# A change to a kernel

A Trainium2 kernel in raw Bass. Each change is traced through the code before it is run; then its result is given, and at the end why.

## The inputs

From the reference program:

~~~python
kernel_name = 'mk_hybrid_d1_jaxref_r8_e1bbb4'
~~~

The reference program's inputs, by name, type and shape:

~~~text
L0_attn_a_x: float32 [4, 512, 128]
L0_attn_a_Wq: float32 [128, 128]
L0_attn_a_bq: float32 [128]
L0_attn_a_Wk: float32 [128, 128]
L0_attn_a_bk: float32 [128]
L0_attn_a_Wv: float32 [128, 128]
L0_attn_a_bv: float32 [128]
L0_attn_a_Wo: float32 [128, 128]
L0_attn_a_bo: float32 [128]
L0_attn_b_Wqkv_w: float32 [3072, 128]
L0_attn_b_Wqkv_b: float32 [3072]
L0_attn_b_Wo_w: float32 [128, 1024]
L0_attn_b_Wo_b: float32 [128]
L0_attn_b_ghost: float32 [16]
L0_ffn_W_r: float32 [128, 128]
L0_ffn_W_k: float32 [128, 128]
L0_ffn_W_v: float32 [128, 128]
L0_ffn_mu_r: float32 [128]
L0_ffn_mu_k: float32 [128]
~~~

## The kernel

This version passes the check below. Parts that the changes do not touch are left out, as marked.

~~~python
from contextlib import ExitStack
import concourse.bass as bass
from concourse import mybir
F32 = mybir.dt.float32
F32R = mybir.dt.float32r
BF16 = mybir.dt.bfloat16
ALU = mybir.AluOpType
ACT = mybir.ActivationFunctionType
AX_X = mybir.AxisListType.X
P = 128
B = 4
S = 512
TILES = S // P
EPS = 1e-5
FLOAT_MAX = 3.0e38
HEADS = 16
HD_A = P // HEADS
GROUP = 4
GROUPS = HEADS // GROUP
BLK = GROUP * HD_A
SCALE_A = HD_A ** -0.5
STEPS = B * GROUPS
SEGS = 8
# ... lines 24 to 27 left out
HD_B = 64
PAIRS = HEADS // 2
SCALE_B = HD_B ** -0.5
CAUSAL = TILES * (TILES + 1) // 2 * P
ROW_AT = [P * i * (i + 1) // 2 for i in range(TILES + 1)]
SQ = 32
QUADS = P // SQ
SLOTS = 13
RUN = 2 * SLOTS * SQ
BLOCKS_IN = 16 * QUADS * QUADS
def nth(b, per, n):
    return max(b * per + n, 0)
LN_ORDER = [(0, b) for b in range(B)] + [(1, 0), (1, 1), (2, 0), (1, 2), (2, 1), (1, 3), (2, 2), (3, 0), (2, 3), (3, 1)] \
    + [(3, 2), (3, 3)]
LN_AT = {key: n for n, key in enumerate(LN_ORDER)}
class Chip:
# ... lines 44 to 47 left out
    def sems(self, *names):
        return [self.ctx.enter_context(self.nc.semaphore(n)) for n in names]
def memory(c):
    c.ps = c.ctx.enter_context(c.nc.psum_tensor("ps", [P, 8, 512], F32))
    c.x_res = c.sb("x_res", [P, B * TILES, P])
    c.ident = c.sb("ident", [P, P])
# ... lines 54 to 58 left out
    c.zero = c.sb("zero", [P, 1])
    c.minus_one = c.sb("minus_one", [P, 1])
    c.ln_carry = c.sb("ln_carry", [P, 1])
# ... lines 62 to 78 left out
    c.ghost = c.sb("ghost", [P, HEADS])
# ... lines 80 to 83 left out
    c.stats = c.sb("stats", [P, TILES, 6])
    c.mean_var = c.sb("mean_var", [P, TILES, 2])
# ... lines 86 to 99 left out
    c.a_tok = c.sb("a_tok", [P, TILES, P])
    c.a_chan = c.sb("a_chan", [P, S])
    c.xt = c.sb("xt", [P, S + 1])
    c.v_b = c.sb("v_b", [P, TILES, HEADS * HD_B])
    c.neg_max_b = c.sb("neg_max_b", [P, HEADS, TILES])
    c.sum_b = c.sb("sum_b", [P, HEADS, TILES])
    c.den_b = c.sb("den_b", [P, 2, TILES])
    c.inv_b = c.sb("inv_b", [P, 4, 2, TILES])
def semaphores(c):
    c.x0_loaded, c.ident_loaded, c.bias_loaded, c.bva_loaded = c.sems(
        "x0_loaded", "ident_loaded", "bias_loaded", "bva_loaded")
    c.ka_loaded, c.qa_loaded, c.va_loaded, c.x_loaded, c.boa_loaded, c.woa_loaded = c.sems(
        "ka_loaded", "qa_loaded", "va_loaded", "x_loaded", "boa_loaded", "woa_loaded")
    c.wb_loaded, c.later_loaded, c.out_stored = c.sems("wb_loaded", "later_loaded", "out_stored")
    c.ident_high, = c.sems("ident_high")
    c.w_hi, c.w_lo, c.set_const, c.wb_scaled, c.wb_high, c.wb_low = c.sems(
        "w_hi", "w_lo", "set_const", "wb_scaled", "wb_high", "wb_low")
    c.ln_stats, c.ln_mean, c.ln_eps, c.ln_rstd, c.ln_xn, c.ln_turned = c.sems(
        "ln_stats", "ln_mean", "ln_eps", "ln_rstd", "ln_xn", "ln_turned")
    c.xn_hi_ok, c.xn_lo_ok, c.x_bias = c.sems(
        "xn_hi_ok", "xn_lo_ok", "x_bias")
    c.n_ps, c.n_free, c.t_ps, c.t_free, c.oa_ps, c.oa_sb, c.oa_inv = c.sems(
        "n_ps", "n_free", "t_ps", "t_free", "oa_ps", "oa_sb", "oa_inv")
    c.ka_low, c.ka_ok, c.qa_low, c.qa_ok, c.m_hi, c.m_lo = c.sems(
        "ka_low", "ka_ok", "qa_low", "qa_ok", "m_hi", "m_lo")
    c.vb_ps, c.vb_ok, c.qb_ps, c.qb_hi, c.qb_lo, c.kb_ps = c.sems(
        "vb_ps", "vb_ok", "qb_ps", "qb_hi", "qb_lo", "kb_ps")
    c.kb_hi, c.kb_lo, c.s_ps, c.s_max, c.s_exp = c.sems(
        "kb_hi", "kb_lo", "s_ps", "s_max", "s_exp")
# ... lines 129 to 134 stand in the diff
    c.xt_ok, c.dx_ok, c.xr_ok, c.xk_ok, c.r_ps, c.k_ps = c.sems(
        "xt_ok", "dx_ok", "xr_ok", "xk_ok", "r_ps", "k_ps")
    c.r_tanh, c.k_relu, c.kact_ok, c.v_ps, c.gated_ok, c.f_added = c.sems(
        "r_tanh", "k_relu", "kact_ok", "v_ps", "gated_ok", "f_added")
def raw_weights(c):
# ... lines 140 to 143 left out
def first_loads_sync(c, sp, d):
    raw_ka, raw_qa, raw_va = raw_weights(c)
    sp.dma_start(c.x_res[:, 0:TILES, :], d["x"][0].rearrange("(t p) d -> p t d", p=P)).then_inc(c.x0_loaded, 16)
    sp.dma_start(raw_ka, d["wka"]).then_inc(c.ka_loaded, 16)
    sp.dma_start(raw_qa, d["wqa"]).then_inc(c.qa_loaded, 16)
    sp.dma_start(raw_va, d["wva"]).then_inc(c.va_loaded, 16)
    sp.dma_start(c.bva[:], d["bva"].partition_broadcast(P)).then_inc(c.bva_loaded, 16)
    sp.dma_start(c.boa[:], d["boa"].partition_broadcast(P)).then_inc(c.boa_loaded, 16)
    sp.dma_start(c.woa[:], d["woa"]).then_inc(c.woa_loaded, 16)
    for b in range(1, B):
        sp.dma_start(c.x_res[:, b * TILES:(b + 1) * TILES, :],
                     d["x"][b].rearrange("(t p) d -> p t d", p=P)).then_inc(c.x_loaded, 16)
def first_loads_scalar(c, act, d):
    act.dma_start(c.ident[:], d["ident"]).then_inc(c.ident_loaded, 16)
    for dst, src in ((c.bka[:], d["bka"]), (c.low_mask[:], d["low_mask"]), (c.bqa[:], d["bqa"])):
        act.dma_start(dst, src).then_inc(c.bias_loaded, 16)
def set_constants(c, pool):
    pool.memset(c.minus_half[:], -0.5).then_inc(c.set_const, 1)
    pool.memset(c.eps[:], EPS).then_inc(c.set_const, 1)
    pool.memset(c.zero[:], 0.0).then_inc(c.set_const, 1)
# ... lines 164 to 173 left out
def later_loads(c, sp, d):
    n = 0
    for dst, src in ((c.v_b[:].rearrange("p t n -> p (t n)")[:, 0:3 * HEADS * HD_B], d["wb"]),
                     (c.causal_mask[:, S - P:S], d["causal"]), (c.bqkb[:], d["bqkb"])):
        sp.dma_start(dst, src).then_inc(c.wb_loaded, 16)
    for dst, src in ((c.wr[:], d["wr"]), (c.wk[:], d["wk"]), (c.wv[:], d["wv"]), (c.mu[:], d["mu"]),
# ... lines 180 to 182 left out
        sp.dma_start(dst, src).then_inc(c.later_loaded, 16)
        n += 16
    sp.wait_ge(c.later_loaded, n)
def scale_later_weights(c, pool):
# ... lines 187 to 190 left out
    pool.tensor_scalar(raw[:, 0:n_q], raw[:, 0:n_q], SCALE_B, None, ALU.mult).then_inc(c.wb_scaled, 1)
    pool.tensor_scalar(c.bqkb[:, 0, :], c.bqkb[:, 0, :], SCALE_B, None, ALU.mult).then_inc(c.wb_scaled, 1)
    pool.memset(c.causal_mask[:, 0:S - P], 0.0).then_inc(c.wb_scaled, 1)
# ... lines 194 to 202 left out
def ln_statistics(c, dve, l, b):
    k = LN_AT[(l, b)]
    for t in range(TILES):
        dve.bn_stats(c.stats[:, t, :], c.x_res[:, bass.ds(b * TILES + t, 1), :]
                     .rearrange("p a d -> p (a d)")).then_inc(c.ln_stats, 1)
    dve.wait_ge(c.ln_eps, k)
    dve.wait_ge(c.ln_stats, nth(k, TILES, TILES))
    if k > 0:
        dve.wait_ge(c.ln_xn, TILES * k)
    dve.memset(c.ln_carry[:], 0.0)
    for t in range(TILES):
        dve.bn_aggr(c.mean_var[:, t, :], c.stats[:, t, :]).then_inc(c.ln_mean, 1)
def ln_normalise(c, dve, l, b):
# ... lines 216 to 218 left out
    for t in range(TILES):
        dve.tensor_scalar(c.xn[:, t, :], c.x_res[:, bass.ds(b * TILES + t, 1), :]
                          .rearrange("p a d -> p (a d)"), c.mean_var[:, t, 0:1], c.rstd[:, t:t + 1],
                          ALU.subtract, ALU.mult).then_inc(c.ln_xn, 1)
def ln_pool(c, pool, l, b):
    k = LN_AT[(l, b)]
    pool.wait_ge(c.ln_mean, nth(k, TILES, TILES))
    pool.tensor_tensor(c.var_eps[:], c.mean_var[:, :, 1], c.eps[:], ALU.add).then_inc(c.ln_eps, 1)
    pool.wait_ge(c.ln_eps, k + 1)
    pool.wait_ge(c.ln_xn, nth(k, TILES, 0))
    pool.tensor_tensor(c.rstd[:], c.var_eps[:], c.minus_half[:], ALU.pow).then_inc(c.ln_rstd, 1)
def ln_tensor(c, pe, l, b, bank):
    k = LN_AT[(l, b)]
    for t in range(TILES):
        pe.wait_ge(c.ln_xn, nth(k, TILES, t + 1))
        mm = pe.transpose(c.ps[:, bank, t * P:(t + 1) * P], c.xn[:, t, :], c.ident[:])
    mm.then_inc(c.ln_turned, 1)
# ... lines 236 to 240 left out
def add_bias(c, pool, l, b, bias):
    pool.wait_ge(c.ln_xn, TILES * (LN_AT[(l, b)] + 1))
    x_b = c.x_res[:, bass.ds(b * TILES, TILES), :]
    pool.tensor_tensor(x_b, x_b, bias[:].rearrange("p (a d) -> p a d", a=1).broadcast_to([P, TILES, P]),
                       ALU.add).then_inc(c.x_bias, 1)
class Mixing:
    def __init__(self, c, f, b):
        self.c, self.b, self.l, self.k = c, b, 2 * f + 1, f * B + b
        self.f, self.ln = f, LN_AT[(2 * f + 1, b)]
        if self.k < 2:
            flat, first = c.probs[:].rearrange("p s n -> p (s n)"), 10 * CAUSAL
        else:
            flat, first = c.v_a[:].rearrange("p b t h d -> p (b t h d)"), 0
        self.dx, self.xr, self.xk, self.gated, self.relu_k, self.k_act, self.tanh_r = \
            [flat[:, first + n * S:first + (n + 1) * S] for n in range(7)]
    def turn_input(self, pe, bank):
        pe.wait_ge(self.c.r_tanh, self.k)
        ln_tensor(self.c, pe, self.l, self.b, bank)
    def keys(self, pe, bank):
        c, k = self.c, self.k
        pe.wait_ge(c.gated_ok, k)
        pe.wait_ge(c.xk_ok, k + 1)
        pe.matmul(c.ps[:, bank, :], c.wk[:], self.xk, start=True, stop=True).then_inc(c.k_ps, 1)
    def receptance(self, pe, bank, shared=False):
        c, k = self.c, self.k
        pe.wait_ge(c.xt_ok, k + 1)
        pe.wait_ge(c.xr_ok, k + 1)
        if shared:
            pe.wait_ge(c.kact_ok, k + 1)
        for t in range(TILES):
            tok = slice(t * P, (t + 1) * P)
            mm = pe.matmul(c.ps[:, bank, tok], self.xr[:, tok], c.wr[:], start=True, stop=True)
        mm.then_inc(c.r_ps, 1)
    def values(self, pe, bank, shared=False):
        c, k = self.c, self.k
        pe.wait_ge(c.kact_ok, k + 1)
        if shared:
            pe.wait_ge(c.r_tanh, k + 1)
        for t in range(TILES):
            tok = slice(t * P, (t + 1) * P)
            mm = pe.matmul(c.ps[:, bank, tok], self.k_act[:, tok], c.wv[:], start=True, stop=True)
        mm.then_inc(c.v_ps, 1)
    def statistics(self, dve):
        if self.f == 0:
            dve.wait_ge(self.c.n_free, n_done("W", self.b))
        else:
            dve.wait_ge(self.c.b_added, self.b + 1)
        ln_statistics(self.c, dve, self.l, self.b)
    def normalise(self, engine):
        ln_normalise(self.c, engine, self.l, self.b)
    def reciprocal(self, pool):
        ln_pool(self.c, pool, self.l, self.b)
# ... lines 293 to 306 left out
    def rectified(self, dve, bank):
# ... lines 308 to 310 left out
        dve.tensor_scalar(self.relu_k, c.ps[:, bank, :], 0.0, None, ALU.max).then_inc(c.k_relu, 1)
    def squared(self, engine):
# ... lines 313 to 315 left out
        engine.tensor_tensor(self.k_act, self.relu_k, self.relu_k, ALU.mult).then_inc(c.kact_ok, 1)
    def rectify(self, act, bank):
        c, k = self.c, self.k
        act.wait_ge(c.k_ps, k + 1)
        act.wait_ge(c.kact_ok, k)
        act.activation(self.relu_k, c.ps[:, bank, :], ACT.Relu).then_inc(c.k_relu, 1)
# ... lines 322 to 326 left out
    def gate(self, dve, bank):
        c, k = self.c, self.k
        dve.wait_ge(c.r_tanh, k + 1)
        dve.wait_ge(c.v_ps, k + 1)
        dve.wait_ge(c.f_added, k)
        dve.scalar_tensor_tensor(out=self.gated, in0=self.tanh_r, scalar=1.0, in1=c.ps[:, bank, :],
                                 op0=ALU.add, op1=ALU.mult).then_inc(c.gated_ok, 1)
    def add(self, dve):
        c, k = self.c, self.k
        dve.wait_ge(c.gated_ok, k + 1)
        x_b = c.x_res[:, self.b * TILES:(self.b + 1) * TILES, :]
        dve.scalar_tensor_tensor(out=x_b, in0=self.gated.rearrange("p (t d) -> p t d", t=TILES),
                                 scalar=0.5, in1=x_b, op0=ALU.mult, op1=ALU.add).then_inc(c.f_added, 1)
    def keep_input(self, act, bank):
        c, k = self.c, self.k
        act.wait_ge(c.ln_turned, self.ln + 1)
        act.wait_ge(c.xr_ok, k)
        act.activation(c.xt[:, 1:S + 1], c.ps[:, bank, :], ACT.Copy).then_inc(c.xt_ok, 1)
    def receive(self, act, bank):
        c, k = self.c, self.k
        act.wait_ge(c.r_ps, k + 1)
        act.wait_ge(c.gated_ok, k)
        act.activation(self.tanh_r, c.ps[:, bank, :], ACT.Tanh, scale=0.5).then_inc(c.r_tanh, 1)
    def store(self, sp, out):
        sp.wait_ge(self.c.f_added, self.k + 1)
        sp.dma_start(out[self.b].rearrange("(t p) d -> p t d", p=P),
                     self.c.x_res[:, self.b * TILES:(self.b + 1) * TILES, :]).then_inc(self.c.out_stored, 16)
# ... lines 354 to 392 left out
def attention(c, d, out):
    nc, ps = c.nc, c.ps
    LAST = STEPS - 1
    ALL = B * PAIRS
    UNITS_OF_PAIR = 2 * TILES
    flat = c.probs[:].rearrange("p s n -> p (s n)")
    mix = [Mixing(c, f, b) for f in range(2) for b in range(B)]
# ... lines 400 to 415 left out
    def turned_of(s, i):
# ... lines 417 to 419 left out
        at = n % SEGS
# ... lines 421 to 423 left out
    def p_rows(i):
        return flat[:, 0:2 * CAUSAL].rearrange("p (a n) -> p a n", a=2)[:, :, ROW_AT[i]:ROW_AT[i + 1]]
    def squares(n):
        at = 2 * CAUSAL + (n % 2) * QUADS * RUN
        return flat[:, at:at + QUADS * RUN].rearrange("p (g r) -> p g r", g=QUADS)
    def turned(n):
        if n % 3 == 2:
            wide = c.q_stack[:].rearrange("p s n -> p (s n)").bitcast(F32)
            return wide[:, 0:QUADS * RUN].rearrange("p (g r) -> p g r", g=QUADS)
        at = 2 * CAUSAL + (2 + n % 3) * QUADS * RUN
        return flat[:, at:at + QUADS * RUN].rearrange("p (g r) -> p g r", g=QUADS)
    def blocks_in(n):
        return c.odd_in if n % 2 else c.even_in
    def out_at(n):
        return c.a_chan[:] if n % 2 else c.o_sb[:]
    inv_chan = c.pre[:, 1, :]
    def exchange(engine, n, g, parts=range(4)):
        engine.wait_ge(c.squares_ok, UNITS_OF_PAIR * (n + 1))
        wait(engine, c.ob_ps, n - 2)
        for h in parts:
            engine.dma_start(turned(n)[SQ * h:SQ * (h + 1), g, :], squares(n)[SQ * g:SQ * (g + 1), h, :])\
                  .then_inc(blocks_in(n), 16)
    VALUE_STEPS = (0, 1, 2, 4)
    OUT_STEP = 3
    def values_before(n):
        b, p = divmod(n, PAIRS)
        return 2 * TILES * b + 2 * sum(1 for v in VALUE_STEPS if v < p)
# ... lines 451 to 458 stand in the diff
        return v % TILES, v % (2 * TILES) // TILES
    def wait(engine, sem, count):
        if count > 0:
            engine.wait_ge(sem, count)
    with nc.Block() as block:
        @block.tensor
        def _(pe):
            def n_slot(*key):
                if key in N_LAST:
                    pe.wait_ge(c.n_free, N_AT[key])
                elif N_AT[key] >= 3:
                    pe.wait_ge(c.n_free, N_AT[key] - 2)
                return ps[:, n_bank(key), :]
            def t_slot(*key):
                if T_AT[key] >= 4:
# ... lines 474 to 476 left out
                    elif before[0] == "F":
                        pe.wait_ge(c.xt_ok, 1)
# ... lines 479 to 490 left out
            def project_values(b):
                out = n_slot("V", b)
                for t in range(TILES):
                    tok = slice(t * P, (t + 1) * P)
                    mm = three_passes(pe, out[:, tok], (c.xn_hi[:, tok], c.xn_lo[:, tok]), (c.wva_hi[:], c.wva_lo[:]))
                mm.then_inc(c.n_ps, 1)
            def turn_input(b):
                t_slot("LN", b)
                ln_tensor(c, pe, 0, b, t_bank(("LN", b)))
            def segment(s, i):
                turned = turned_of(s, i)
                for a in range(2):
# ... lines 503 to 510 left out
                    if turned is not None:
                        n, g, j, kt = turned
# ... lines 513 to 517 left out
            def turn_maxima(g):
# ... lines 519 to 521 left out
                for qt in range(TILES):
                    mm = pe.matmul(out[:, qt * P:(qt + 1) * P],
                                   c.max_cols[:, qt, :, :].rearrange("p j r -> p (j r)"), c.ident_r[:],
                                   start=False, stop=qt == TILES - 1)
                mm.then_inc(c.t_ps, 1)
            def times_values(g, kt):
# ... lines 528 to 532 left out
                pe.wait_ge(c.t_free, t_done("T", SEGS * g + 2 * kt + 1, 1))
                for j in range(GROUP):
                    mm = pe.matmul(ps[BLK * j:BLK * (j + 1), 7, :],
                                   c.v_a[:, b % 2, kt, GROUP * (g % GROUPS) + j, :], probs(j, kt),
                                   start=(kt == 0), stop=(kt == TILES - 1))
                mm.then_inc(c.oa_ps, 1)
            def turn_output(g):
                pe.wait_ge(c.oa_sb, g + 1)
                out = n_slot("O", g)
                for qt in range(TILES):
                    mm = pe.transpose(out[:, qt * P:(qt + 1) * P], c.o_sb[:, qt * P:(qt + 1) * P], c.ident[:])
                mm.then_inc(c.n_ps, 1)
            def turn_batch(b):
                pe.wait_ge(c.n_free, n_done("O", GROUPS * b + GROUPS - 1))
                out = ps[:, t_bank(("A", b)), :] if b == B - 1 else t_slot("A", b)
                for t in range(TILES):
                    mm = pe.transpose(out[:, t * P:(t + 1) * P], c.a_tok[:, t, :], c.ident[:])
                mm.then_inc(c.t_ps, 1)
            def output_product(b):
                pe.wait_ge(c.t_free, t_done("A", b))
                out = n_slot("W", b)
                for t in range(TILES):
                    mm = pe.matmul(out[:, t * P:(t + 1) * P], c.a_chan[:, t * P:(t + 1) * P], c.woa[:],
                                   start=True, stop=True)
                mm.then_inc(c.n_ps, 1)
# ... lines 558 to 594 left out
            def project_b(n, which, bank, done):
                col = which * HEADS * HD_B + (n % PAIRS) * P
                three_passes(pe, ps[:, bank, :], (c.wb_hi[:, col:col + P], c.wb_lo[:, col:col + P]),
                             (c.xn_hi[:], c.xn_lo[:])).then_inc(done, 1)
            def scores(n, i):
                w = (i + 1) * P
                q = slice(i * P, (i + 1) * P)
# ... lines 602 to 604 left out
                wait(pe, c.s_exp, UNITS_OF_PAIR * n + 2 * i - 2)
                for q_part, k_part in ((0, 2), (1, 2), (0, 3)):
                    for a in range(2):
                        rows = slice(HD_B * a, HD_B * (a + 1))
                        mm = pe.matmul(ps[:, 2 * (i % 2) + a, 0:w], part(n, q_part)[rows, q],
                                       part(n, k_part)[rows, 0:w],
                                       start=(q_part, k_part) == (0, 2), stop=(q_part, k_part) == (0, 3))
                mm.then_inc(c.s_ps, 1)
# ... lines 613 to 634 stand in the diff
                        h = (2 * n + a) % HEADS
                        first = (a * SLOTS + 4 * kt) * SQ
                        rows = slice(HD_B * a, HD_B * (a + 1))
                        out = ps[rows, 6, :].rearrange("p (g n) -> p g n", g=QUADS)[:, :, kt * SQ:P]
                        mm = pe.matmul(out, c.v_b[:, kt, h * HD_B:(h + 1) * HD_B],
                                       turned(n)[:, :, first:first + P - kt * SQ],
                                       start=(kt == 0), stop=(kt == TILES - 1))
                if kts[-1] == TILES - 1:
                    mm.then_inc(c.ob_ps, 1)
            def project_values_b(n, v):
                t, half = value_tile(v)
                tok = slice(t * P, (t + 1) * P)
                col = 2 * HEADS * HD_B + half * S
# ... lines 648 to 651 left out
                three_passes(pe, ps[:, value_bank(v), :], (c.xn_hi[:, tok], c.xn_lo[:, tok]),
                             (c.wb_hi[:, col:col + S], c.wb_lo[:, col:col + S])).then_inc(c.vb_ps, 1)
            def output_product_b(n):
                b, p = divmod(n, PAIRS)
                pe.wait_ge(c.o_normal, n + 1)
                if p == 0:
                    wait(pe, c.b_added, b)
                    pe.matmul(ps[:, 4, :], c.causal_mask[0:SQ, 0:P], c.causal_mask[0:SQ, :], start=True, stop=False)
                for t in range(TILES):
# ... lines 661 to 667 stand in the diff
                b, p = divmod(n, PAIRS)
                wait(pe, c.vb_ok, values_before(n))
                if p == PAIRS - 1:
                    pe.wait_ge(c.xn_lo_ok, B + b + 2)
                project_b(n + 1, 0, 7, c.qb_ps)
                m = mix[2 + (n - 1) // PAIRS]
                if p == 4:
                    pe.wait_ge(c.xt_ok, m.k + 1)
# ... lines 676 to 679 left out
                if p == 0 and n > 0:
                    pe.wait_ge(c.gated_ok, m.k + 1)
                project_b(n + 1, 1, 5, c.kb_ps)
            def last_steps():
# ... lines 684 to 725 left out
                pe.wait_ge(c.gated_ok, 2)
                pe.wait_ge(c.r_tanh, 2)
            def step_b(n):
# ... lines 729 to 746 left out
                else:
                    wait(pe, c.kb_lo, min(n + 2, ALL))
# ... lines 749 to 762 left out
                if n >= 4:
                    output_product_b(n - 4)
                if n >= 3:
                    turn_reciprocals(n - 3)
# ... lines 767 to 769 left out
            turn_input(0)
# ... lines 771 to 777 left out
            pe.wait_ge(c.woa_loaded, 16)
            pe.wait_ge(c.set_const, 8)
            pe.wait_ge(c.ident_high, 1)
            for s in range(STEPS):
                step(s)
# ... lines 783 to 806 stand in the diff
                j, qt = scores_of(s, i)
                if i == 0 and s >= 2:
                    dve.wait_ge(c.m_lo, s - 1)
                for a in range(2):
                    dve.wait_ge(c.n_ps, n_done("N", s, i, a))
                    dve.tensor_reduce(c.neg_max[:, s % 2, j + a, qt:qt + 1], ps[:, n_bank(("N", s, i, a)), :], AX_X,
                                      ALU.max, negate=True).then_inc(c.n_free, 1)
            def divide(g):
                at = BLK * (g % GROUPS)
                o = ps[:, n_bank(("O", g)), :].rearrange("p (t j d) -> p t j d", t=TILES, j=GROUP)
                dve.wait_ge(c.n_ps, n_done("O", g))
                dve.reciprocal(c.inv_a[:], o[:, :, :, HD_A]).then_inc(c.oa_inv, 1)
# ... lines 819 to 821 left out
                dve.tensor_tensor(c.a_tok[:, :, at:at + BLK].rearrange("p t (j d) -> p t j d", j=GROUP),
                                  o[:, :, :, 0:HD_A],
                                  c.inv_a[:].rearrange("p t (j a) -> p t j a", a=1)
                                  .broadcast_to([P, TILES, GROUP, HD_A]), ALU.mult).then_inc(c.n_free, 1)
            def keep_values(b):
# ... lines 827 to 829 left out
                dve.tensor_tensor(c.v_a[:, b % 2, :, :, 0:HD_A],
                                  ps[:, n_bank(("V", b)), :].rearrange("p (t h d) -> p t h d", t=TILES, h=HEADS),
                                  c.bva[:].rearrange("p (a h d) -> p a h d", a=1, h=HEADS)
                                  .broadcast_to([P, TILES, HEADS, HD_A]), ALU.add).then_inc(c.n_free, 1)
            def add_output(b):
                dve.wait_ge(c.n_ps, n_done("W", b))
                dve.wait_ge(c.x_bias, b + 1)
# ... lines 837 to 843 left out
            def stack_first_q():
                dve.wait_ge(c.t_free, t_done("Q", 0))
                dve.tensor_scalar(q_low(0), c.pre[:, 1, :], c.low_mask[:, 1:2], None, ALU.mult).then_inc(c.qa_low, 1)
# ... lines 847 to 867 left out
            def low(n, which, hi_ready, done, bank=7):
                dve.wait_ge(hi_ready, n + 1)
                dve.scalar_tensor_tensor(out=part(n, 2 * which + 1), in0=ps[:, bank, :],
                                         scalar=c.bqkb[:, which, n % PAIRS:n % PAIRS + 1],
                                         in1=part(n, 2 * which).bitcast(F32),
                                         op0=ALU.add, op1=ALU.subtract).then_inc(done, 1)
            def maxima_b(n, i):
                w = (i + 1) * P
                dve.wait_ge(c.s_ps, TILES * n + i + 1)
                if i == 0:
                    wait(dve, c.s_exp, UNITS_OF_PAIR * (n - PAIRS + 1))
                for a in range(2):
                    h = (2 * n + a) % HEADS
                    s = ps[:, 2 * (i % 2) + a, 0:w]
                    dve.tensor_tensor_reduce(out=s, in0=s, in1=c.causal_mask[:, S - w:S], scale=-1.0,
                                             scalar=FLOAT_MAX, op0=ALU.add, op1=ALU.min,
                                             accum_out=c.neg_max_b[:, h, i:i + 1]).then_inc(c.s_max, 1)
            def turn_squares(n, i):
                dve.wait_ge(c.s_exp, UNITS_OF_PAIR * n + 2 * i + 2)
                if i == 0:
                    wait(dve, blocks_in(n), BLOCKS_IN * (n // 2))
                for a in range(2):
# ... lines 890 to 904 stand in the diff
                dve.wait_ge(c.vb_ps, v + 1)
                wait(dve, c.ob_ps, PAIRS * b if half else PAIRS * b - PAIRS // 2)
                dve.tensor_tensor(c.v_b[:, kt, half * S:(half + 1) * S], ps[:, value_bank(v), :],
                                  c.bvb[:, half * S:(half + 1) * S], ALU.add).then_inc(c.vb_ok, 1)
            def add_output_b(b):
                dve.wait_ge(c.wob_ps, PAIRS * (b + 1))
                dve.wait_ge(c.x_bias, B + b + 1)
                x_b = c.x_res[:, b * TILES:(b + 1) * TILES, :]
                dve.tensor_tensor(x_b, ps[:, 4, :].rearrange("p (t d) -> p t d", t=TILES), x_b, ALU.add)\
                   .then_inc(c.b_added, 1)
            def input_low_b(b, bank=7):
                dve.wait_ge(c.xn_hi_ok, B + b + 1)
                dve.tensor_tensor(c.xn_lo[:], ps[:, bank, :], c.xn_hi[:].bitcast(F32), ALU.subtract)\
                   .then_inc(c.xn_lo_ok, 1)
            def last_steps():
# ... lines 920 to 936 left out
                mix[1].gate(dve, 1)
                mix[1].add(dve)
                low(0, 1, c.kb_hi, c.kb_lo, 2)
                mix[2].statistics(dve)
            def step_b(n):
                b, p = divmod(n, PAIRS)
                m = mix[2 + b]
                maxima_b(n, 0)
                if n == 0:
                    divide(LAST)
                if n >= 1:
                    turn_squares(n - 1, 3)
                maxima_b(n, 1)
# ... lines 950 to 960 stand in the diff
                if p == 7:
                    m.gate(dve, 5)
# ... lines 963 to 969 stand in the diff
                    if b + 1 < B:
                        dve.wait_ge(c.f_added, b + 2)
                        ln_statistics(c, dve, 2, b + 1)
                if p == 4:
# ... lines 974 to 980 stand in the diff
            dve.tensor_copy(c.ident_r[:], c.ident[:]).then_inc(c.ident_high, 1)
            dve.wait_ge(c.x0_loaded, 16)
            ln_statistics(c, dve, 0, 0)
            dve.wait_ge(c.ka_loaded, 16)
            split_weights(c, dve, c.wka_hi[:], c.wka_lo[:], raw_ka, 1)
# ... lines 986 to 993 left out
            dve.wait_ge(c.x_loaded, (B - 1) * 16)
            dve.wait_ge(c.bva_loaded, 16)
            dve.wait_ge(c.set_const, 8)
            for s in range(STEPS):
                step(s)
# ... lines 999 to 1015 stand in the diff
            def keep_k(n):
                act.wait_ge(c.t_ps, t_done("K", n))
                act.wait_ge(c.ka_ok, n)
                act.activation(c.pre[:, 0, :], ps[:, t_bank(("K", n)), :], ACT.Identity,
                               bias=c.bka[:, n % GROUPS:n % GROUPS + 1]).then_inc(c.t_free, 1)
# ... lines 1021 to 1025 left out
            def set_maxima(g):
                act.wait_ge(c.t_ps, t_done("M", g))
                act.activation(q_turned(g), ps[:, t_bank(("M", g)), :], ACT.Copy).then_inc(c.t_free, 1)
            def exponentials(s, i):
# ... lines 1030 to 1032 left out
                n, g, j, kt = turned
                if g >= 1:
                    act.wait_ge(c.oa_ps, TILES * (g - 1) + kt + 1)
# ... lines 1036 to 1039 left out
            def keep_output(g):
# ... lines 1041 to 1043 left out
                act.activation(c.o_sb[:], ps[:, 7, :], ACT.Copy).then_inc(c.oa_sb, 1)
            def keep_turned(b):
# ... lines 1046 to 1048 left out
                act.activation(c.a_chan[:], ps[:, t_bank(("A", b)), :], ACT.Copy).then_inc(c.t_free, 1)
            def input_high(b):
# ... lines 1051 to 1054 left out
                act.activation(c.xn_hi[:], ps[:, t_bank(("LN", b)), :], ACT.Copy).then_inc(c.xn_hi_ok, 1)
# ... lines 1056 to 1079 left out
            def high(n, which, ps_ready, done, bank=7):
                act.wait_ge(ps_ready, n + 1)
                wait(act, c.s_ps, TILES * (n - 1))
                act.activation(part(n, 2 * which), ps[:, bank, :], ACT.Identity,
                               bias=c.bqkb[:, which, n % PAIRS:n % PAIRS + 1]).then_inc(done, 1)
            def exponentials_b(n, i):
# ... lines 1086 to 1088 left out
                wait(act, c.squares_ok, UNITS_OF_PAIR * (n - 1) + 2 * (i + 1))
                if i == 0:
                    wait(act, c.den_ok, n - PAIRS + 1)
                for a in range(2):
                    h = (2 * n + a) % HEADS
                    act.wait_ge(c.s_max, UNITS_OF_PAIR * n + 2 * i + a + 1)
                    act.activation(p_rows(i)[:, a, :], ps[:, 2 * (i % 2) + a, 0:w], ACT.Exp,
                                   scale=-1.0, bias=c.neg_max_b[:, h, i:i + 1], accum_out=c.sum_b[:, h, i:i + 1])\
# ... lines 1097 to 1104 stand in the diff
                act.activation(out_at(n).rearrange("p (t g q) -> p t g q", t=TILES, g=QUADS),
                               ps[:, 6, :].rearrange("p (g t q) -> p t g q", g=QUADS, t=TILES), ACT.Copy)\
                   .then_inc(c.ob_sb, 1)
            def input_high_b(b, bank=7):
                act.wait_ge(c.ln_turned, LN_AT[(2, b)] + 1)
                if b == 0:
                    act.wait_ge(c.t_ps, t_done("Q", LAST))
                    act.wait_ge(c.n_ps, n_done("V", B - 1))
                else:
                    act.wait_ge(c.vb_ps, 2 * TILES * b)
                    act.wait_ge(c.kb_ps, PAIRS * b)
                act.activation(c.xn_hi[:], ps[:, bank, :], ACT.Copy).then_inc(c.xn_hi_ok, 1)
# ... lines 1117 to 1142 left out
            def step_b(n):
# ... lines 1144 to 1163 left out
                if p == 6:
                    if b + 1 < B:
                        input_high_b(b + 1)
                    m.receive(act, 5)
                if p == 7 and b == B - 1:
                    mix[6].keep_input(act, 7)
                if n >= 3:
                    keep_reciprocals(n - 3)
# ... lines 1172 to 1178 left out
            for n in range(2):
                keep_k(n)
                keep_q(n)
            for s in range(STEPS):
                step(s)
# ... lines 1184 to 1201 stand in the diff
        def _(sp):
# ... lines 1203 to 1210 stand in the diff
                mix[B + b].store(sp, out)
            sp.wait_ge(c.out_stored, B * 16)
        @block.gpsimd
        def _(pool):
            def split_maxima(g):
# ... lines 1216 to 1223 left out
            def masked(which, low):
                return (low, c.pre[:, which, :], c.low_mask[:, which:which + 1].broadcast_to([P, S]), ALU.mult)
# ... lines 1226 to 1266 left out
            def widen_reciprocals(n):
                heads = slice((2 * n) % HEADS, (2 * n) % HEADS + 2)
                pool.wait_ge(c.s_exp, UNITS_OF_PAIR * (n + 1))
                wait(pool, c.wide_ok, n)
                pool.tensor_tensor(c.den_b[:], c.sum_b[:, heads, :],
                                   c.ghost[:, heads].rearrange("p (a b) -> p a b", b=1)
                                   .broadcast_to([P, 2, TILES]), ALU.add).then_inc(c.den_ok, 1)
                pool.wait_ge(c.den_ok, n + 1)
                pool.tensor_tensor(c.inv_b[:, n % 4, :, :], c.den_b[:],
                                   c.minus_one[:].rearrange("p (a b) -> p a b", a=1).broadcast_to([P, 2, TILES]),
                                   ALU.pow).then_inc(c.inv_ok, 1)
                pool.wait_ge(c.inv_ok, n + 1)
                wait(pool, c.r_turned, n)
                pool.tensor_tensor(c.a_tok[:].rearrange("p t (a d) -> p t a d", a=2),
                                   c.inv_b[:, n % 4, :, :].rearrange("p a (t d) -> p t a d", d=1)
                                   .broadcast_to([P, TILES, 2, HD_B]),
                                   c.zero[:].rearrange("p (a b d) -> p a b d", a=1, b=1)
                                   .broadcast_to([P, TILES, 2, HD_B]), ALU.add).then_inc(c.wide_ok, 1)
            def divide_output(n):
                pool.wait_ge(c.ob_sb, n + 1)
                pool.wait_ge(c.r_sb, n + 1)
                pool.tensor_tensor(out_at(n), out_at(n), inv_chan, ALU.mult).then_inc(c.o_normal, 1)
# ... lines 1289 to 1303 left out
            for n in range(1, ALL):
                b, p = divmod(n, PAIRS)
                m = mix[2 + b]
                if n >= 4:
                    divide_output(n - 4)
                if n >= 3:
                    widen_reciprocals(n - 3)
                if n == 1:
                    m.reciprocal(pool)
                    m.normalise(pool)
# ... lines 1314 to 1317 left out
                        ln_normalise(c, pool, 2, b + 1)
                if p == 5 and b + 1 < B:
                    add_bias(c, pool, 2, b + 1, c.bob)
                if p == 6:
                    mix[3 + b].reciprocal(pool)
# ... lines 1323 to 1333 stand in the diff
        c = Chip(nc, ctx)
        memory(c)
        semaphores(c)
        attention(c, d, out)
def kernel(**inputs):
# ... lines 1339 to 1375 left out
~~~

## The check

Each version is built for the chip and then run in the instruction-level simulator with its race detector on. The run must end, and the outputs must be finite and agree with the reference within bounds. A version can fail by a data race, a semaphore race, a deadlock, NaN or inf, wrong values, a read of memory that it has not written, or a refusal by the build. The simulator fills memory that was never written with NaN and refuses most reads of bytes that still belong to an earlier tile.

## Change 1, to the kernel above

~~~diff
--- before.py
+++ after.py
@@ -129,6 +129,8 @@
     c.den_ok, c.inv_ok, c.r_turned, c.r_sb, c.o_normal = c.sems(
         "den_ok", "inv_ok", "r_turned", "r_sb", "o_normal")
     c.wide_ok, = c.sems("wide_ok")
+    c.end_turned, c.end_dve, c.end_act, c.end_den, c.end_inv = c.sems(
+        "end_turned", "end_dve", "end_act", "end_den", "end_inv")
     c.squares_ok, c.even_in, c.odd_in = c.sems("squares_ok", "even_in", "odd_in")
     c.ob_ps, c.ob_sb, c.wob_ps, c.b_added = c.sems(
         "ob_ps", "ob_sb", "wob_ps", "b_added")
@@ -451,8 +453,23 @@
     def values_for(n):
         b, p = divmod(n, PAIRS)
         return 2 * TILES * b + (TILES if p < PAIRS // 2 else 2 * TILES)
+    END = ALL - 3
     def r_bank(n):
-        return 6 if n < ALL - 3 else 7
+        return 6 if n < END else (7, 5, 2)[n - END]
+    def last_turned(which):
+        at = 2 * CAUSAL + QUADS * RUN + S * which
+        return flat[:, at:at + S]
+    def last_block(a, k):
+        bank, at = {0: (a, 0), 1: (2 + a, 0), 2: (4, 2 * P * a), 3: (2 + a, 3 * P)}[k]
+        return last_turned(bank)[:, at:at + S - P * k]
+    def wide_at(n):
+        at = 2 * CAUSAL + 3 * QUADS * RUN + S * (n - END)
+        return flat[:, at:at + S]
+    def recip_at(n):
+        if n < END:
+            return inv_chan
+        at = 2 * CAUSAL + 3 * QUADS * RUN + S * (3 + n - END)
+        return flat[:, at:at + S] if n < ALL - 1 else last_turned(5)
     def value_bank(v):
         return 7 if v % 2 else 5
     def value_tile(v):
@@ -613,22 +630,26 @@
             def turn_reciprocals(n):
                 if r_bank(n) == 6:
                     pe.wait_ge(c.ob_sb, n + 1)
+                elif n == END:
+                    pe.wait_ge(c.xt_ok, mix[6].k + 1)
+                elif n == END + 1:
+                    pe.wait_ge(c.end_dve, 2)
                 else:
-                    wait(pe, c.r_sb, n)
-                    pe.wait_ge(c.xt_ok, mix[6].k + 1)
+                    pe.wait_ge(c.end_act, 2)
                 pe.wait_ge(c.wide_ok, n + 1)
                 for t in range(TILES):
-                    mm = pe.transpose(ps[:, r_bank(n), t * P:(t + 1) * P], c.a_tok[:, t, :], c.ident[:])
+                    wide = c.a_tok[:, t, :] if n < END else wide_at(n)[:, t * P:(t + 1) * P]
+                    mm = pe.transpose(ps[:, r_bank(n), t * P:(t + 1) * P], wide, c.ident[:])
                 mm.then_inc(c.r_turned, 1)
             def times_values_b(n, kts):
                 if kts[0] == 0:
                     pe.wait_ge(c.vb_ok, values_for(n))
                     if n == 0:
                         pe.wait_ge(c.n_free, n_done("W", B - 1))
-                    if n > 0 and r_bank(n - 1) == 6:
-                        pe.wait_ge(c.r_sb, n)
+                    if n > END:
+                        pe.wait_ge(c.o_normal, n)
                     else:
-                        wait(pe, c.ob_sb, n)
+                        wait(pe, c.r_sb, n)
                     pe.wait_ge(blocks_in(n), BLOCKS_IN * (n // 2 + 1))
                 for kt in kts:
                     for a in range(2):
@@ -661,7 +682,10 @@
                     tok = slice(t * P, (t + 1) * P)
                     mm = pe.matmul(ps[:, 4, tok], out_at(n)[:, tok], c.wob[:, p, :],
                                    start=False, stop=(p == PAIRS - 1 and t == TILES - 1))
-                mm.then_inc(c.wob_ps, 1)
+                    if n == ALL - 1:
+                        mm.then_inc(c.wob_ps, 1)
+                if n < ALL - 1:
+                    mm.then_inc(c.wob_ps, 1)
             def all_values(n):
                 times_values_b(n, range(TILES))
             def project_next(n):
@@ -783,24 +807,51 @@
             last_steps()
             for n in range(ALL):
                 step_b(n)
-            all_values(ALL - 3)
-            output_product_b(ALL - 4)
-            turn_reciprocals(ALL - 3)
+            def turn_last(i, k, a):
+                bank, at = {0: (a, i * P), 1: (2 + a, (i - 1) * P), 2: (5, 2 * P * a + (i - 2) * P), 3: (2 + a, 3 * P)}[k]
+                return pe.transpose(ps[:, bank, at:at + P], p_rows(i)[:, a, k * P:(k + 1) * P], c.ident[:])
+            def last_values():
+                n = ALL - 1
+                pe.wait_ge(c.end_dve, 3)
+                pe.wait_ge(c.end_act, 2)
+                for kt in range(TILES):
+                    for a in range(2):
+                        h = (2 * n + a) % HEADS
+                        mm = pe.matmul(ps[HD_B * a:HD_B * (a + 1), 0, kt * P:S], c.v_b[:, kt, h * HD_B:(h + 1) * HD_B],
+                                       last_block(a, kt), start=(kt == 0), stop=(kt == TILES - 1))
+                mm.then_inc(c.ob_ps, 1)
+            all_values(END)
             pe.wait_ge(c.s_exp, UNITS_OF_PAIR * ALL - 2)
-            mix[6].keys(pe, 1)
-            mix[6].receptance(pe, 0)
-            all_values(ALL - 2)
-            turn_reciprocals(ALL - 2)
-            output_product_b(ALL - 3)
-            mix[6].values(pe, 1)
-            output_product_b(ALL - 2)
+            pe.wait_ge(c.gated_ok, mix[5].k + 1)
+            for a in range(2):
+                for i in range(3):
+                    turn_last(i, 0, a)
+                turn_last(2, 2, a)
+            pe.wait_ge(c.s_exp, UNITS_OF_PAIR * ALL)
+            turn_last(3, 0, 0).then_inc(c.end_turned, 1)
+            turn_last(3, 0, 1).then_inc(c.end_turned, 1)
+            turn_last(3, 2, 0)
+            turn_last(3, 2, 1).then_inc(c.end_turned, 1)
+            for a in range(2):
+                for i in range(1, TILES):
+                    turn_last(i, 1, a)
+                turn_last(3, 3, a).then_inc(c.end_turned, 1)
+            turn_reciprocals(END)
+            output_product_b(END - 1)
+            all_values(END + 1)
+            turn_reciprocals(END + 1)
+            last_values()
             turn_reciprocals(ALL - 1)
-            all_values(ALL - 1)
+            output_product_b(END)
+            mix[6].keys(pe, 7)
+            output_product_b(END + 1)
+            mix[6].receptance(pe, 1)
             output_product_b(ALL - 1)
-            mix[7].turn_input(pe, 0)
-            mix[7].keys(pe, 1)
+            mix[6].values(pe, 3)
+            mix[7].turn_input(pe, 6)
+            mix[7].keys(pe, 5)
             mix[7].receptance(pe, 0)
-            mix[7].values(pe, 1)
+            mix[7].values(pe, 2)
         @block.vector
         def _(dve):
             def maxima(s, i):
@@ -890,15 +941,57 @@
                     to = squares(n).rearrange("p g (a s q) -> p a s g q", a=2, s=SLOTS)[:, a, bass.ds(i, i + 1, step=3), :, :]
                     dve.transpose(to, p_rows(i)[:, a, :].rearrange("p (k g q) -> p k g q", g=QUADS, q=SQ))\
                        .then_inc(c.squares_ok, 1)
-            def divide_last():
-                n = ALL - 1
+            def last_reciprocals(n):
+                heads = slice((2 * n) % HEADS, (2 * n) % HEADS + 2)
+                slot = c.inv_b[:, n % 4, :, :]
+                dve.wait_ge(c.s_exp, UNITS_OF_PAIR * (n + 1))
+                dve.wait_ge(c.wide_ok, n - 3)
+                dve.tensor_tensor(slot, c.sum_b[:, heads, :],
+                                  c.ghost[:, heads].rearrange("p (a b) -> p a b", b=1)
+                                  .broadcast_to([P, 2, TILES]), ALU.add).then_inc(c.end_den, 1)
+                dve.wait_ge(c.end_den, n - END + 1)
+                dve.reciprocal(slot, slot).then_inc(c.end_inv, 1)
+                dve.wait_ge(c.end_inv, n - END + 1)
+                dve.wait_ge(c.ob_ps, END)
+                dve.tensor_tensor(wide_at(n).rearrange("p (t a d) -> p t a d", t=TILES, a=2),
+                                  slot.rearrange("p a (t d) -> p t a d", d=1).broadcast_to([P, TILES, 2, HD_B]),
+                                  c.zero[:].rearrange("p (a b d) -> p a b d", a=1, b=1)
+                                  .broadcast_to([P, TILES, 2, HD_B]), ALU.add).then_inc(c.wide_ok, 1)
+            def divide_last(n):
                 dve.wait_ge(c.ob_ps, n + 1)
                 dve.wait_ge(c.r_sb, n + 1)
                 dve.wait_ge(c.wob_ps, n - 1)
-                dve.tensor_tensor(out_at(n).rearrange("p (t g q) -> p t g q", t=TILES, g=QUADS),
-                                  ps[:, 6, :].rearrange("p (g t q) -> p t g q", g=QUADS, t=TILES),
-                                  inv_chan.rearrange("p (t g q) -> p t g q", t=TILES, g=QUADS), ALU.mult)\
-                   .then_inc(c.o_normal, 1)
+                if n == END:
+                    dve.wait_ge(c.o_normal, n)
+                if n < ALL - 1:
+                    dve.tensor_tensor(out_at(n).rearrange("p (t g q) -> p t g q", t=TILES, g=QUADS),
+                                      ps[:, 6, :].rearrange("p (g t q) -> p t g q", g=QUADS, t=TILES),
+                                      recip_at(n).rearrange("p (t g q) -> p t g q", t=TILES, g=QUADS), ALU.mult)\
+                       .then_inc(c.o_normal, 1)
+                else:
+                    dve.tensor_tensor(out_at(n), ps[:, 0, :], recip_at(n), ALU.mult).then_inc(c.o_normal, 1)
+            def keep_last(count, bank, which):
+                dve.wait_ge(c.end_turned, count)
+                dve.wait_ge(c.odd_in, BLOCKS_IN * (PAIRS * B // 2 - 1))
+                dve.tensor_copy(last_turned(which), ps[:, bank, :]).then_inc(c.end_dve, 1)
+            def last_output_and_statistics():
+                b = B - 1
+                k = LN_AT[(3, b)]
+                dve.wait_ge(c.x_bias, B + b + 1)
+                for t in range(TILES + 1):
+                    if t < TILES:
+                        x_t = c.x_res[:, b * TILES + t, :]
+                        dve.wait_ge(c.wob_ps, PAIRS * B + t)
+                        dve.tensor_tensor(x_t, ps[:, 4, t * P:(t + 1) * P], x_t, ALU.add).then_inc(c.b_added, 1)
+                    if t > 0:
+                        dve.wait_ge(c.b_added, b + t)
+                        dve.bn_stats(c.stats[:, t - 1, :], c.x_res[:, b * TILES + t - 1, :]).then_inc(c.ln_stats, 1)
+                dve.wait_ge(c.ln_eps, k)
+                dve.wait_ge(c.ln_stats, nth(k, TILES, TILES))
+                dve.wait_ge(c.ln_xn, TILES * k)
+                dve.memset(c.ln_carry[:], 0.0)
+                for t in range(TILES):
+                    dve.bn_aggr(c.mean_var[:, t, :], c.stats[:, t, :]).then_inc(c.ln_mean, 1)
             def keep_values_b(v):
                 kt, half = value_tile(v)
                 b = v // (2 * TILES)
@@ -950,11 +1043,13 @@
                 if n + 1 < ALL:
                     low(n + 1, 0, c.qb_hi, c.qb_lo)
                     low(n + 1, 1, c.kb_hi, c.kb_lo, 5)
-                turn_squares(n, 0)
+                if n < ALL - 1:
+                    turn_squares(n, 0)
                 if p == 4 and b > 0:
                     add_output_b(b - 1)
                 maxima_b(n, 2)
-                turn_squares(n, 1)
+                if n < ALL - 1:
+                    turn_squares(n, 1)
                 if p in VALUE_STEPS:
                     for v in (0, 1):
                         keep_values_b(values_before(n) + v)
@@ -963,7 +1058,8 @@
                 if p == 6 and b + 1 < B:
                     input_low_b(b + 1)
                 maxima_b(n, 3)
-                turn_squares(n, 2)
+                if n < ALL - 1:
+                    turn_squares(n, 2)
                 if n == 0:
                     add_output(B - 1)
                 if p == 3:
@@ -974,7 +1070,7 @@
                     m.mixed(dve)
                 if p == 5:
                     mix[3 + b].statistics(dve)
-                if p == 7:
+                if p == 7 and b + 1 < B:
                     m.add(dve)
             raw_ka, raw_qa, raw_va = raw_weights(c)
             dve.wait_ge(c.ident_loaded, 16)
@@ -999,17 +1095,24 @@
             last_steps()
             for n in range(ALL):
                 step_b(n)
-            turn_squares(ALL - 1, 3)
+            last_reciprocals(END)
+            last_reciprocals(END + 1)
+            keep_last(1, 0, 0)
+            keep_last(3, 5, 4)
+            keep_last(5, 3, 3)
+            divide_last(END)
+            last_reciprocals(ALL - 1)
+            mix[5].add(dve)
+            divide_last(END + 1)
             mix[6].mixed(dve)
-            mix[6].gate(dve, 1)
+            divide_last(ALL - 1)
+            last_output_and_statistics()
+            mix[6].gate(dve, 3)
+            mix[7].normalise(dve)
             mix[6].add(dve)
-            divide_last()
-            add_output_b(B - 1)
-            mix[7].statistics(dve)
-            mix[7].normalise(dve)
             mix[7].difference(dve)
             mix[7].mixed(dve)
-            mix[7].gate(dve, 1)
+            mix[7].gate(dve, 2)
             mix[7].add(dve)
         @block.scalar
         def _(act):
@@ -1097,8 +1200,13 @@
                        .then_inc(c.s_exp, 1)
             def keep_reciprocals(n):
                 act.wait_ge(c.r_turned, n + 1)
-                wait(act, c.o_normal, n)
-                act.activation(inv_chan, ps[:, r_bank(n), :], ACT.Copy).then_inc(c.r_sb, 1)
+                if n < END:
+                    wait(act, c.o_normal, n)
+                act.activation(recip_at(n), ps[:, r_bank(n), :], ACT.Copy).then_inc(c.r_sb, 1)
+            def keep_last(count, bank, which):
+                act.wait_ge(c.end_turned, count)
+                act.wait_ge(c.odd_in, BLOCKS_IN * (PAIRS * B // 2 - 1))
+                act.activation(last_turned(which), ps[:, bank, :], ACT.Copy).then_inc(c.end_act, 1)
             def keep_output_b(n):
                 act.wait_ge(c.ob_ps, n + 1)
                 wait(act, c.wob_ps, n - 1)
@@ -1184,18 +1292,15 @@
             last_steps()
             for n in range(ALL):
                 step_b(n)
-            keep_output_b(ALL - 3)
-            exchange(act, ALL - 1, 2)
-            exchange(act, ALL - 1, 3)
-            keep_reciprocals(ALL - 3)
-            mix[6].rectify(act, 1)
+            keep_last(2, 1, 1)
+            keep_last(4, 2, 2)
+            for n in range(END, ALL):
+                keep_reciprocals(n)
+            mix[6].rectify(act, 7)
             mix[6].square(act)
-            mix[6].receive(act, 0)
-            keep_output_b(ALL - 2)
-            keep_reciprocals(ALL - 2)
-            keep_reciprocals(ALL - 1)
-            mix[7].keep_input(act, 0)
-            mix[7].rectify(act, 1)
+            mix[6].receive(act, 1)
+            mix[7].keep_input(act, 6)
+            mix[7].rectify(act, 5)
             mix[7].square(act)
             mix[7].receive(act, 0)
         @block.sync
@@ -1203,8 +1308,9 @@
             first_loads_sync(c, sp, d)
             later_loads(c, sp, d)
             for n in range(ALL):
-                for g in range(QUADS - 1 if n + 1 < ALL else QUADS - 2):
-                    exchange(sp, n, g)
+                if n + 1 < ALL:
+                    for g in range(QUADS - 1):
+                        exchange(sp, n, g)
                 if n == 3 * PAIRS + 2:
                     mix[4].store(sp, out)
             for b in range(1, B):
@@ -1323,11 +1429,6 @@
                     mix[3 + b].normalise(pool)
             divide_output(ALL - 4)
             mix[6].difference(pool)
-            widen_reciprocals(ALL - 3)
-            divide_output(ALL - 3)
-            widen_reciprocals(ALL - 2)
-            widen_reciprocals(ALL - 1)
-            divide_output(ALL - 2)
             mix[7].reciprocal(pool)
 def build(nc, d, out):
     with ExitStack() as ctx:
~~~

### Trace

1. The diff, in order.
   - New semaphores: `end_turned, end_dve, end_act, end_den, end_inv`.
   - New views in `flat`: `last_turned`, `last_block`, `wide_at`, `recip_at`. `r_bank` becomes 7, 5, 2 for pairs 29, 30, 31.
   - `turn_reciprocals` and `times_values_b` get new waits.
   - `output_product_b(31)` increments `wob_ps` after each of its four matmuls.
   - The PE tail is rewritten: `turn_last`, `last_values`, new banks for `mix[6]` and `mix[7]`.
   - DVE gains `last_reciprocals`, `keep_last`, `divide_last(n)` and `last_output_and_statistics`. `turn_squares(31, ..)` and the late `m.add` go.
   - ACT gains `keep_last` and drops output copies 29 and 30. SP and ACT drop exchange 31. Pool drops widenings 29 to 31 and divisions 29 and 30.

2. Addresses. CAUSAL = 1280, QUADS*RUN = 3328, END = 29. `p_rows` is 0..2560. Odd squares are 5888..9216. The `turned` slot for n%3 = 1 is 12544..15872. `last_turned(0..5)` covers 5888..8960, inside the odd squares. `wide_at(29..31)` covers 12544..14080, and `recip_at(29), (30)` cover 14080..15104. Does exchange 29 still read the odd squares? `dve.wait_ge(c.odd_in, BLOCKS_IN * (PAIRS * B // 2 - 1))` is 256*15 = 3840, exactly the fifteen odd exchanges 1..29. Pair 28 used the `turned` slot, and `dve.wait_ge(c.ob_ps, END)` waits for its product. Both regions are free when overwritten.

3. `turn_last` by hand. k=0 fills banks 0 and 1 at i*128. k=1 fills banks 2 and 3 at 0..384. k=2 fills bank 5 at 256a + (i-2)*128. k=3 takes columns 384..512 of banks 2 and 3. `last_block` returns widths 512, 384, 256, 128 from the matching copies. `end_turned` reaches 1, 2, 3, 4, 5 as banks 0, 1, 5, 2, 3 finish, and the copies wait on those same numbers. MATMULs complete in program order, so every copy reads a finished bank.

4. Are the target banks free? The wait for `s_exp` 254 covers banks 0 and 1 through row 2 of pair 31, and `gated_ok` 6 covers bank 5, which `mix[5].gate(dve, 5)` read. `s_exp` 256 precedes the writes to banks 2 and 3. No earlier reader remains.

5. `last_values` writes bank 0 after `end_dve` 3 and `end_act` 2. kt=0 with start covers all 512 columns on each 64-row half, and later kt add to columns kt*128 onward. The two halves lie in different quadrants, so one start does not clear the other's bits. The result is in token order, and `divide_last(31)` reads it without the permutation. The arithmetic holds.

6. Bank 6: `times_values_b(29)` waits for `r_sb` 29 and pair 30 waits for `o_normal` 30, given by `divide_last(29)`. Turns of reciprocals use bank 7 after `xt_ok` 7, bank 5 after `end_dve` 2 and bank 2 after `end_act` 2. Later, `mix[6]` keys use bank 7 after `o_normal` 30, which follows `r_sb` 30. Receptance uses bank 1 after `end_act` 2 and values use bank 3 after `end_dve` 3. `mix[7]` uses 6, 5, 0, 2 after `o_normal` 32, which covers their last readers.

7. Tail progress. `divide_last(29)` needs `wob_ps` 28, `divide_last(30)` needs 29 and `divide_last(31)` needs 30. PE issues product 28 before values 30, and product 29 before `mix[6].keys`, which needs DVE's `mixed` after `divide_last(30)`. ACT copies all three reciprocals before `rectify`. No cycle appears.

8. `wide_ok` now has two incrementing engines. Pool's last increment is the 29th, for pair 28. DVE's first, for pair 29, follows `dve.wait_ge(c.wide_ok, n - 3)` = 26 and `ob_ps` 29. Does that put it behind pool's 29th? `ob_ps` 29 needs `r_sb` 28, hence only pool's 28th. The turn of pair 28 comes after its `ob_sb`, so after `ob_ps` 29. The printed waits leave PE's wait for 29 open to either increment. Some order could come from PE's position for `scores(31, 3)`, in left-out lines of `step_b`. By contrast, `o_normal` has an explicit `dve.wait_ge(c.o_normal, n)` for END. This stays a possible semaphore race, undecided by what is printed.

9. Reciprocal slots: `inv_b[:, 3]` for pair 31 was last read by pool for pair 27, whose increment is the 28th and precedes `ob_ps` 29. The new `end_den` and `end_inv` waits of 1, 2, 3 separate DVE's own dependent operations.

10. `last_output_and_statistics`. PE in `output_product_b(31)` runs, for t = 0..3,
   `mm = pe.matmul(ps[:, 4, tok], ...)` and `mm.then_inc(c.wob_ps, 1)`, giving 32, 33, 34, 35. DVE runs `dve.wait_ge(c.wob_ps, PAIRS * B + t)` and then reads `ps[:, 4, t * P:(t + 1) * P]`. At t=0 it waits for 32 and reads columns 0..128. Value 32 comes from the first matmul only, while PE proceeds with no wait to columns 128..256 of the same bank 4 on all 128 partitions.
   Do the disjoint columns make this safe? The bytes do not overlap and each tile is final when read. But the Trainium skill, in PSUM (Partial Sum Buffer), says a TensorE write and a VectorE read in one bank and quadrant at once are a collision even at disjoint columns, and that guarding must be by bank. Nothing makes PE wait for `b_added` between its four matmuls. The same happens at t=1 against matmul 2 and t=2 against matmul 3; only t=3 is clear. Before the change the single increment followed the last matmul, so DVE read bank 4 with PE finished.

11. Statistics otherwise: each `bn_stats` waits for `b_added` 3+t, and the `ln_stats`, `ln_eps` and `ln_xn` waits are those of `ln_statistics`. `mix[5].add` precedes `mix[6].gate`, which needs `f_added` 6. These close.

12. Weighing. The bank 4 overlap follows wholly from printed lines: three of four reads have an unordered PE write in the same bank and quadrants. The `wide_ok` order in step 8 would be met earlier but depends on unseen lines. Values, addresses and progress hold. The forecast is a PSUM bank conflict at the last output product, with a semaphore race on `wide_ok` as the second possibility.

Verdict before the run: it fails with a data race (chance of passing: 30 in 100).

### Result

The version failed with a semaphore race.

~~~text
SemaphoreRace: DVE (I-6242) increments semaphore 158:wide_ok from 29 to 30 and is not ordered after PE (I-4131)'s wait for it >= 29, which can be met by Pool (I-9896) (incremented it to 29) and also by this update: on hardware the wait may pass after either.
~~~

## Why change 1 failed

Another version passed the same check. Against the failing version (the hunks that bear on the fault; one other is left out):

~~~diff
--- before.py
+++ after.py
@@ -129,8 +129,8 @@
     c.den_ok, c.inv_ok, c.r_turned, c.r_sb, c.o_normal = c.sems(
         "den_ok", "inv_ok", "r_turned", "r_sb", "o_normal")
     c.wide_ok, = c.sems("wide_ok")
-    c.end_turned, c.end_dve, c.end_act, c.end_den, c.end_inv = c.sems(
-        "end_turned", "end_dve", "end_act", "end_den", "end_inv")
+    c.end_turned, c.end_dve, c.end_act, c.end_den, c.end_inv, c.end_wide = c.sems(
+        "end_turned", "end_dve", "end_act", "end_den", "end_inv", "end_wide")
     c.squares_ok, c.even_in, c.odd_in = c.sems("squares_ok", "even_in", "odd_in")
     c.ob_ps, c.ob_sb, c.wob_ps, c.b_added = c.sems(
         "ob_ps", "ob_sb", "wob_ps", "b_added")
@@ -636,7 +636,10 @@
                     pe.wait_ge(c.end_dve, 2)
                 else:
                     pe.wait_ge(c.end_act, 2)
-                pe.wait_ge(c.wide_ok, n + 1)
+                if n < END:
+                    pe.wait_ge(c.wide_ok, n + 1)
+                else:
+                    pe.wait_ge(c.end_wide, n - END + 1)
                 for t in range(TILES):
                     wide = c.a_tok[:, t, :] if n < END else wide_at(n)[:, t * P:(t + 1) * P]
                     mm = pe.transpose(ps[:, r_bank(n), t * P:(t + 1) * P], wide, c.ident[:])
@@ -682,10 +685,7 @@
                     tok = slice(t * P, (t + 1) * P)
                     mm = pe.matmul(ps[:, 4, tok], out_at(n)[:, tok], c.wob[:, p, :],
                                    start=False, stop=(p == PAIRS - 1 and t == TILES - 1))
-                    if n == ALL - 1:
-                        mm.then_inc(c.wob_ps, 1)
-                if n < ALL - 1:
-                    mm.then_inc(c.wob_ps, 1)
+                mm.then_inc(c.wob_ps, 1)
             def all_values(n):
                 times_values_b(n, range(TILES))
             def project_next(n):
@@ -956,7 +956,7 @@
                 dve.tensor_tensor(wide_at(n).rearrange("p (t a d) -> p t a d", t=TILES, a=2),
                                   slot.rearrange("p a (t d) -> p t a d", d=1).broadcast_to([P, TILES, 2, HD_B]),
                                   c.zero[:].rearrange("p (a b d) -> p a b d", a=1, b=1)
-                                  .broadcast_to([P, TILES, 2, HD_B]), ALU.add).then_inc(c.wide_ok, 1)
+                                  .broadcast_to([P, TILES, 2, HD_B]), ALU.add).then_inc(c.end_wide, 1)
             def divide_last(n):
                 dve.wait_ge(c.ob_ps, n + 1)
                 dve.wait_ge(c.r_sb, n + 1)
@@ -1106,7 +1088,8 @@
             divide_last(END + 1)
             mix[6].mixed(dve)
             divide_last(ALL - 1)
-            last_output_and_statistics()
+            add_output_b(B - 1)
+            mix[7].statistics(dve)
             mix[6].gate(dve, 3)
             mix[7].normalise(dve)
             mix[6].add(dve)
~~~

`wide_ok` has two producers. Pool's `widen_reciprocals` increments it 29 times, for pairs 0 to 28. DVE's `last_reciprocals` then increments the same semaphore from pair 29 (`END`) on.

PE's named wait for 29 is `pe.wait_ge(c.wide_ok, n + 1)` in `turn_reciprocals(28)`. Before its first increment DVE waits for `wide_ok` 26, `s_exp` 240 and `ob_ps` 29. PE's turn of pair 28 waits for `ob_sb` 29, so PE has raised `ob_ps` to 29 before it reaches the wait for 29. `ob_ps` therefore cannot place DVE after that wait, and the message says nothing else does.

The rule behind the message: an update that can also meet a wait must be ordered after it, or after the increments that the wait counted.

The repair gives DVE its own `end_wide`, and PE waits for `n - END + 1` on it for pairs 29 to 31. `wide_ok` is then Pool's alone. This cures the race.

By the code a chip could be harmed. The printed waits do not hold DVE until Pool's 29th increment, so 28 from Pool plus one from DVE could release PE while Pool still writes `c.a_tok`. The run itself had Pool reach 29 first; the harmful order was not run.

The trace in hindsight. Step 8 found the two producers and the open order, then called the race "possible", "undecided by what is printed". Step 12 ranked it below the bank 4 overlap even though it "would be met earlier".

Two printed facts point further toward the race than step 8 took them, though they do not settle it. `pe.wait_ge(c.ob_sb, n + 1)` puts the turn of pair 28 after `ob_ps` 29, which step 8 itself noted. In `step_b`, `turn_reciprocals(n - 3)` stands last among the printed calls, after `output_product_b(n - 4)`, so any scores issued before it give DVE no order behind it. The place of `scores(31, 3)` is not printed; the message shows that it gave no such order. A mere order from `scores(31, 3)` was hoped for without a line that showed it.

Step 10's second fault rests on the Trainium skill's page on PSUM: a TensorE write and a VectorE read in one bank and quadrant collide even at disjoint columns. The run stopped before that place, so it is not run. The passing version lacks it: `mm.then_inc(c.wob_ps, 1)` again follows the last matmul, and `add_output_b(B - 1)` waits for 32.

To carry over. When a change lets a second engine increment a counting semaphore, check that its first increment is ordered after every earlier wait on that semaphore, or after the increments that such a wait counts; a shared predecessor such as `ob_ps` 29 gives no such order.
